# A change to a kernel

A Trainium2 kernel in raw Bass. Each change is traced through the code before it is run; then its result is given, and at the end why.

## The inputs

From the reference program:

~~~python
kernel_name = 'mk_xattn_ffn_d1_seqx_r2_4f4bd9'
~~~

The reference program's inputs, by name, type and shape:

~~~text
x: float32 [8, 512, 2048]
ctx_4096: float32 [8, 512, 2048]
L0_ffn_A_w: float32 [512, 2048]
L0_ffn_B_w: float32 [2048, 512]
L0_ffn_Wq_w: float32 [16, 2048]
L0_ffn_keys: float32 [64, 16]
~~~

## The kernel

This version passes the check below. Parts that the changes do not touch are left out, as marked.

~~~python
from contextlib import ExitStack
import numpy as np
import concourse.bass as bass
from concourse import mybir
F32 = mybir.dt.float32
F32R = mybir.dt.float32r
ALU = mybir.AluOpType
ACT = mybir.ActivationFunctionType
B, L, D = 8, 512, 2048
P = 128
CH = 512
GPB = D // CH
GROUPS = B * GPB
LT = L // P
CT = CH // P
# ... lines 16 to 20 left out
TOKENS = B * L
# ... lines 22 to 28 left out
def transform_tables():
    H = L // 2
# ... lines 31 to 36 left out
    fwd = []
    for par in range(2):
        th = 2 * pi * np.outer(p + 0.5, cyc[par]) / L
# ... lines 40 to 42 left out
        fwd += [c, s]
    no_mean = fwd[0].copy()
    no_mean[:, 0] = 0.0
    fwd.append(no_mean)
    for par in range(2):
        near = 2 * pi * np.outer(p + 0.5, neg[par]) / (2 * L)
        far = 2 * pi * np.outer(255 - p + 0.5, neg[par]) / (2 * L)
        fwd += [(cos(near) - cos(far)) / 2, (cos(near) + cos(far)) / 2,
                (sin(near) + sin(far)) / 2, (sin(near) - sin(far)) / 2]
    t = np.arange(L) + 0.5
    ones = -np.stack([sin(2 * pi * np.outer(t, neg[par]) / (2 * L)).sum(0) for par in range(2)], 1)
    evens, odds = [], []
    for par in range(2):
        even = 2.0 * cos(2 * pi * np.outer(cyc[par], np.arange(P + 1)) / L) / L
        odd = -2.0 * sin(2 * pi * np.outer(cyc[par], np.arange(P + 1)) / L) / L
        odd[:, 0] = 0.0
        if par == 0:
            even[0] = alt(np.arange(P + 1)) / L
# ... lines 61 to 67 left out
    for par in range(2):
        for fn in (cos, sin):
            for half in range(2):
# ... lines 71 to 73 left out
                m = fn(2 * pi * np.outer(near[half], f) / L)
# ... lines 75 to 83 left out
    for par in range(2):
        for fn in (cos, sin):
            for half in range(2):
                m = fn(2 * pi * np.outer(near[half], neg[par]) / (2 * L))
# ... lines 88 to 90 left out
    def both(fn, f, length):
        return [2.0 * fn(2 * pi * np.outer(f, n + 0.5) / length) / (2 * L) for n in (p, 255 - p)]
    cyc_cos, cyc_sin = ([both(fn, cyc[par], L) for par in range(2)] for fn in (cos, sin))
    neg_cos, neg_sin = ([both(fn, neg[par], 2 * L) for par in range(2)] for fn in (cos, sin))
    for half, n in enumerate((p, 255 - p)):
        cyc_cos[0][half][0] /= 2
        cyc_sin[0][half][0] = alt(n) / (2 * L)
# ... lines 98 to 103 left out
    return {
        "fwd": cat(fwd), "lags": cat(lags), "wts": cat(wts), "back": cat(back), "ones": cat([ones]),
        "ident": np.eye(P, dtype=np.float32),
    }
def build_program(nc, x, ctx, a_w, b_w, wq_w, keys, tables, out):
    with ExitStack() as st:
        place = [st]
        def sb(name, shape, dt=F32):
            return place[0].enter_context(nc.sbuf_tensor(name, shape, dt))
        def under(name, shape):
            with nc.sbuf_tensor(name, shape, F32) as buf:
                return buf
        def ps(name, shape):
            return place[0].enter_context(nc.psum_tensor(name, shape, F32))
        def sem(name):
            return st.enter_context(nc.semaphore(name))
        ident, pace = sb("ident", [P, P]), sb("pace", [P, 32])
        sum_x, square_x = sb("sum_x", [P, LT, GPB]), sb("square_x", [P, LT, GPB])
        total_x, near_mean = sb("total_x", [P, 4, LT]), sb("near_mean", [P, LT])
        bn_x, norm_x = sb("bn_x", [P, LT, GPB, 6]), [sb(f"norm_x{n}", [P, LT, 2]) for n in range(2)]
        rstd2, shift2 = sb("rstd2", [P, TT]), sb("shift2", [P, TT])
        early = ExitStack()
        place[0] = early
# ... lines 127 to 133 stand in the diff
        v_neg[1], v_cyc[1] = sb("v_neg1", [P, 6, CH]), sb("v_cyc1", [P, 6, CH])
        w_hi, w_lo = sb("w_hi", [P, LT, CH], F32R), sb("w_lo", [P, LT, CH], F32R)
        wts_hi, wts_lo = sb("wts_hi", [P, 16, P], F32R), sb("wts_lo", [P, 16, P], F32R)
        prod = sb("prod", [P, 2, 4, CH])
        r_f, back = sb("r_f", [P, 8, CH]), sb("back", [P, 12, P])
        att_sb = sb("att_sb", [P, 4, CH])
        ones, rstd, shift = sb("ones", [P, 2]), sb("rstd", [P, LT]), sb("shift", [P, LT])
        consts = sb("consts", [P, 1 + LT])
        top, exp_top = sb("top", [P, CT, 16]), sb("exp_top", [P, CT, TOPK])
        neg_max, exp_sum, inv_sum = sb("neg_max", [P, CT]), sb("exp_sum", [P, CT]), sb("inv_sum", [P, CT])
        evac_ps = [ps(f"evac{s}", [P, CH]) for s in range(2)]
        lag_ps = [ps(f"lag{s}", [P, L]) for s in range(2)]
        pair_ps = ps("pair", [P, 4, CH])
        early.close()
        place[0] = st
        rows = [sb(f"rows{n}", [P, D]) for n in range(2)]
        xin, cin = sb("xin", [P, D // 2]), sb("cin", [P, D // 2])
        a_in = under("a_in", [P, KD, NFFN])
        a_lo, a_hi = sb("a_lo", [P, KD, NFFN], F32R), sb("a_hi", [P, KD, NFFN], F32R)
        rows += [sb(f"rows{n}", [P, D]) for n in range(2, RING)]
        xn, xt, xt_full = sb("xn", [P, D]), sb("xt", [P, 2, KD, P], F32R), sb("xt_full", [P, 2, 4, P])
        wq, keys4, q_sb = sb("wq", [P, KD, 32]), sb("keys4", [P, EXPERTS]), sb("q_sb", [P, P])
        best, best_neg, best_exp = sb("best", [P, TOPE]), sb("best_neg", [P, 1]), sb("best_exp", [P, TOPE])
        gate_sum, gate_inv = sb("gate_sum", [P, 1]), sb("gate_inv", [P, 1])
        scores, rest = sb("scores", [P, EXPERTS]), sb("rest", [P, EXPERTS])
        score_exp, gate = sb("score_exp", [P, EXPERTS]), sb("gate", [P, EXPERTS])
        zg = sb("zg", [P, NFFN])
        zt_hi, zt_lo = sb("zt_hi", [P, KN, P], F32R), sb("zt_lo", [P, KN, P], F32R)
        b_in = under("b_in", [P, 4, KN, 512])
        b_lo, b_hi = sb("b_lo", [P, 4, KN, 512], F32R), sb("b_hi", [P, 4, KN, 512], F32R)
# ... lines 164 to 176 left out
        evac_ready, evac_act, evac_dve, minus_done = sem("evac_ready"), sem("evac_act"), sem("evac_dve"), sem("minus_done")
        dc_scaled, dc_ready, dc_put = sem("dc_scaled"), sem("dc_ready"), sem("dc_put")
        w_hi_done, w_lo_done = sem("w_hi_done"), sem("w_lo_done")
        pair_ready, prod_ready, add_done = sem("pair_ready"), sem("prod_ready"), sem("add_done")
        lag_ready, cos_copied, lag_folded, low_copied, corr_summed = (
            sem("lag_ready"), sem("cos_copied"), sem("lag_folded"), sem("low_copied"), sem("corr_summed"))
        topk_step, exp_done, inv_done, picked = sem("topk_step"), sem("exp_done"), sem("inv_done"), sem("picked")
        weighted, w_folded = sem("weighted"), sem("w_folded")
# ... lines 185 to 210 left out
        def at_group(arr, k, r, off):
            q, later = quarter(r, off)
            return arr[bass.ds(k + later, 1), :, :, q * CH:(q + 1) * CH].rearrange("o p j c -> (o p) j c")
        def turned(l):
            return (evac_ps[0][:], pair_ps[:, 2, :], pair_ps[:, 3, :], evac_ps[1][:])[l]
        def left_in(t):
            return evac_ps[t][:] if t < 2 else lag_ps[t - 2][:]
# ... lines 218 to 223 left out
        def evac_wt(i, n):
            return 12 * i + 4 + n - (8 if is_step(i, GROUPS) else 0)
        def pair_x(i, n):
            return n if is_step(i, 0) else 8 * i - 6 + n
        def pair_w(i, n):
            return 8 * i - 4 + n - (2 if is_step(i, GROUPS) else 0)
        def pair_out(i, n):
            return 8 * i + n - (2 if is_step(i, GROUPS) else 0)
        def prod_x(i, n):
            return n if is_step(i, 0) else 6 * i - 4 + n
        def prod_w(i, n):
            return 6 * i - 2 + n - (2 if is_step(i, GROUPS) else 0)
# ... lines 236 to 245 left out
        NORM_STEPS = LT + 1
        def steps(body):
            for i in range(GROUPS + 1):
                k, r = (i - 3) // GPB, (i - 3) % GPB
                body(k, r, i < GROUPS, i >= 1, i + 1 < GROUPS, k + 2 < B)
# ... lines 251 to 254 left out
        HALVES = (slice(0, D // 2), slice(D // 2, D))
# ... lines 256 to 277 left out
        def _(sp):
# ... lines 279 to 282 left out
            def load_last(k, r, off):
                q, later = quarter(r, off)
                row = ctx[bass.ds(k + later, 1), LAST_ROW:LAST_ROW + 1, q * CH:(q + 1) * CH].rearrange("o p c -> (o p) c")
                sp.dma_start(v_last[:], row.broadcast_to((P, CH))).then_inc(last_loaded, 16)
            def load_stat(k, r, dst, signal):
                sp.dma_start(dst, x_t[bass.ds(k + 2, 1), :, :, r * CH:(r + 1) * CH]
                             .rearrange("o p j c -> (o p) j c")).then_inc(signal, 16)
            for q, buf in enumerate((e[:], pick[:], p_f[:], r_f[:, 4:8, :])):
                load_stat(-2, q, buf, start_loaded[q])
            load_v(-1, 1, 0)
            sp.dma_start(fwd[:].rearrange("p n m -> p (n m)"), tables["fwd"]).then_inc(fwd_loaded, 16)
# ... lines 294 to 300 left out
            def body(k, r, a, b, f, s):
                i = 4 * k + 3 + r
                if i + 2 < GROUPS:
                    sp.wait_ge(pair_ready, pair_x(i, 1) + 1)
                    load_x(k, r, 2)
                if f:
                    sp.wait_ge(evac_ready, evac_neg(i, 3) + 1)
                    load_v(k, r, 1)
                    sp.wait_ge(dc_scaled, i + 1)
                    sp.wait_ge(evac_dve, 2 * i + 2)
                    load_last(k, r, 1)
                for g in (1, 2) if is_step(i, 0) else (3, 4) if is_step(i, 1) else (i + 3,):
                    if g < GPB * (B - 1):
                        sp.wait_ge(stat_used, LT * (g + 1))
                        load_stat(g // GPB - 1, g % GPB, stat_in[:], stat_loaded)
                if is_step(i, GROUPS - 1):
                    last_group(i)
                if is_step(i, GROUPS):
# ... lines 319 to 339 left out
            def last_group(i):
                sp.wait_ge(stored, 16 * GPB)
                sp.wait_ge(pair_ready, pair_x(i - 1, 1) + 1)
                sp.wait_ge(stat_used, LT * (1 + GPB * (B - 1)))
# ... lines 344 to 352 left out
                sp.wait_ge(dc_ready, i + 1)
# ... lines 354 to 356 left out
                sp.wait_ge(prod_ready, prod_w(i, 3) + 1)
# ... lines 358 to 360 left out
            def last_step(i):
# ... lines 362 to 365 left out
                sp.wait_ge(prod_ready, prod_w(i, 1) + 1)
# ... lines 367 to 379 left out
            def tile_step(u, k, r, a, b, f):
# ... lines 381 to 387 left out
                if is_step(u, 1):
                    sp.wait_ge(stored, 16 * GROUPS)
# ... lines 390 to 398 left out
        def _(pe):
# ... lines 400 to 425 left out
            def body(k, r, a, b, f, s):
                i = 4 * k + 3 + r
                def ctx_cyclic():
                    pe.wait_ge(v_ready, i + 1)
                    for n, fold in enumerate((0, 3, 2, 1)):
                        if n < 2:
                            if not is_step(i, 0):
                                pe.wait_ge(picked, CT * (i - 1) + n + 1)
                        else:
                            pe.wait_ge(evac_act, 6 * i + n - 1)
                        nc.tensor.matmul(evac_ps[n % 2][:], fwd[:, n, :], vf[:, fold, :], start=True, stop=True).then_inc(evac_ready, 1)
                def x_spectrum(n):
                    if n == 0:
                        pe.wait_ge(x_ready, i + 1)
                    if is_step(i, 1):
                        pe.wait_ge(prod_ready, prod_x(0, n) + 1)
                    elif not is_step(i, 0):
                        if n == 0:
                            pe.wait_ge(even_copied, i - 1)
                        else:
                            pe.wait_ge(att_done, i - 1)
# ... lines 447 to 454 stand in the diff
                            pe.wait_ge(evac_dve, 2 * i + 1)
                        t = 5 + 4 * (n // 2) + 2 * (n % 2)
                        first, second = (3, 1) if n % 2 == 0 else (0, 2)
                        nc.tensor.matmul(evac_ps[n % 2][:], fwd[:, t, :], vf[:, first, :], start=True, stop=False)
                        nc.tensor.matmul(evac_ps[n % 2][:], fwd[:, t + 1, :], vf[:, second, :], start=False, stop=True).then_inc(evac_ready, 1)
                def turn_weights():
                    if is_step(i, 1):
                        pe.wait_ge(tables_loaded, 16 * 5)
                    pe.wait_ge(w_folded, W_FOLDS * i)
                    for l in range(LT):
                        if l == 0 and a:
                            pe.wait_ge(evac_act, 6 * i + 6)
                        elif l == 1 and a:
                            pe.wait_ge(prod_ready, prod_x(i, 1) + 1)
                        elif l == 1:
                            pe.wait_ge(att_done, i - 1)
                        elif l == 3 and a:
                            pe.wait_ge(evac_dve, 2 * i + 2)
                        for t in range(CT):
                            last = nc.tensor.transpose(turned(l)[:, t * P:(t + 1) * P], pick[:, t, l * P:(l + 1) * P], ident[:])
                        last.then_inc(evac_ready, 1)
                def corr(tiles):
                    if is_step(i, 0):
                        pe.wait_ge(tables_loaded, 16 * 5)
                    pe.wait_ge(add_done, prod_x(i, 1) + 1)
                    for t in tiles:
                        if t >= 2:
# ... lines 482 to 487 stand in the diff
                            last = nc.tensor.matmul(lag_ps[t % 2][:, cols], p_f[:, row, ch], lags[:, cols], start=True, stop=True)
                        last.then_inc(lag_ready, 1)
                def weights_spectrum(n):
                    blk = W_BLOCKS[n]
                    if n >= 2:
                        pe.wait_ge(prod_ready, prod_w(i, n - 2) + 1)
                    elif a:
                        pe.wait_ge(prod_ready, prod_x(i, n) + 1)
                    elif n == 0:
                        pe.wait_ge(even_copied, i - 1)
                    else:
                        pe.wait_ge(att_done, i - 1)
                    if is_step(i, 1) and n == 0:
                        pe.wait_ge(tables_split, SPLITS)
                    cos_in, sin_in = (0, 2) if blk < 2 else (2, 0)
                    for part, first in sorted(enumerate((cos_in, sin_in)), key=lambda pf: pf[1]):
                        if n == 0:
                            pe.wait_ge(w_lo_done, LT * (i - 1) + first + 2)
                        for h in range(2):
                            t = 4 * blk + 2 * part + h
                            last = split_mm(pair_ps[:, 2 * (n % 2) + part, :], wts_hi[:, t, :], wts_lo[:, t, :],
                                            w_hi[:, first + h, :], w_lo[:, first + h, :], h == 0, h == 1)
                    last.then_inc(pair_ready, 1)
                def out_row(bank, n):
                    row = ((5, 7, 0), (4, 6, 1), (5, 7, 2), (4, 6, 3))[bank][n]
                    return nc.tensor.matmul(pair_ps[:, bank, :], back[:, 3 * bank + n, :], r_f[:, row, :], start=n == 0, stop=n == 2)
# ... lines 514 to 521 stand in the diff
                    corr((0, 1))
                if b:
                    for n in range(4):
                        weights_spectrum(n)
                if is_step(i, GROUPS):
                    turn_tile(0, 0)
                    turn_tile(0, 1)
                if a:
                    corr((2, 3))
                if b:
                    pe.wait_ge(prod_ready, prod_w(i, 2) + 1)
                    pe.wait_ge(add_done, prod_w(i, 1) + 1)
                    for bank in (0, 1):
                        out_row(bank, 0)
                        out_row(bank, 1)
                    pe.wait_ge(prod_ready, prod_w(i, 3) + 1)
# ... lines 538 to 540 left out
                    if is_step(i, GROUPS):
# ... lines 542 to 547 left out
                    if is_step(i, GROUPS):
# ... lines 549 to 554 left out
            def tile_step(u, k, r, a, b, f):
# ... lines 556 to 558 left out
                if b:
                    if is_step(u, 1):
                        pe.wait_ge(att_done, GROUPS)
# ... lines 562 to 608 left out
        def _(dve):
# ... lines 610 to 614 left out
            def statistics(src, q, n, tiles=range(LT)):
# ... lines 616 to 619 left out
            def means(m):
                for j in range(LT):
                    nc.vector.bn_aggr(norm_x[0][:, j, :], bn_x[:, j, :, :].rearrange("p g s -> p (g s)")).then_inc(norm_step, 1)
            def later_means(m):
                mean, var = norm_x[0][:, :, 0], norm_x[0][:, :, 1]
                sums, squares, off, off_square = (total_x[:, n, :] for n in range(4))
                done = 4 * (m - 1)
                dve.wait_ge(stat_used, LT * (GPB * m + 1))
                nc.vector.tensor_reduce(sums, sum_x[:], mybir.AxisListType.X, ALU.add).then_inc(mean_step, 1)
                nc.vector.tensor_reduce(squares, square_x[:], mybir.AxisListType.X, ALU.add).then_inc(mean_step, 1)
                dve.wait_ge(mean_step, done + 2)
                nc.vector.scalar_tensor_tensor(off, sums, 1.0 / D, near_mean[:], ALU.mult, ALU.add).then_inc(mean_step, 1)
                dve.wait_ge(norm_ready, NORM_OPS * m)
                nc.vector.tensor_scalar(mean, sums, 1.0 / D, None, ALU.mult).then_inc(norm_step, 1)
                dve.wait_ge(mean_step, done + 3)
                nc.vector.tensor_tensor(off_square, off, off, ALU.mult).then_inc(mean_step, 1)
                dve.wait_ge(mean_step, done + 4)
                nc.vector.scalar_tensor_tensor(var, squares, 1.0 / D, off_square, ALU.mult, ALU.subtract).then_inc(norm_step, LT - 1)
            def first_normalizers():
# ... lines 639 to 646 left out
                nc.vector.scalar_tensor_tensor(rstd[:], near, 1.5, root, ALU.add, ALU.mult).then_inc(norm_ready, 2)
                dve.wait_ge(norm_ready, 4)
                nc.vector.tensor_tensor(shift[:], mv[:, :, 0], rstd[:], ALU.mult).then_inc(norm_ready, 1)
            def first_fold():
                xf = xfs[0]
                for n in range(2):
                    dve.wait_ge(normed, 2 * n + 2)
                    nc.vector.tensor_tensor(half_fold[:, n, :], xf[:, 2 * n, :], xf[:, 2 * n + 1, :], ALU.add)
# ... lines 655 to 657 left out
                nc.vector.tensor_tensor(xf[:, 0:2, :], half_fold[:, 0:4:2, :], half_fold[:, 1:4:2, :], ALU.add)
# ... lines 659 to 663 left out
            for q, buf in enumerate((e[:], pick[:], p_f[:], r_f[:, 4:8, :])):
                dve.wait_ge(start_loaded[q], 16)
                statistics(buf, q, 0 if q == GPB - 1 else None)
            hold(stat_used, LT)
# ... lines 668 to 677 left out
            def tile_low(t, q):
                dve.wait_ge(tp_hi, tp_at(t, q) + 1)
                part = slice(4 * q, 4 * q + 4)
# ... lines 681 to 686 left out
            def tile_mean(t):
# ... lines 688 to 690 left out
                nc.vector.tensor_scalar(root2, mean2[:, 1:2], EPS, None, ALU.add).then_inc(stat2_step, 1)
            def tile_normalizer(t):
# ... lines 693 to 700 left out
                nc.vector.scalar_tensor_tensor(rstd2[:, col], root2, 1.5, near2, ALU.add, ALU.mult).then_inc(norm2_ready, 1)
# ... lines 702 to 704 left out
            def body(k, r, a, b, f, s):
                i = 4 * k + 3 + r
                cur, before = (r + 1) % 2, r % 2
                def products(idx, pair, vs, plus_one):
                    c_ps, s_ps = (pair_ps[:, 2 * pair + part, :].unsqueeze(1).broadcast_to((P, 2, CH)) for part in range(2))
                    slot = prod[:, pair, :, :]
                    if not (isinstance(idx, int) and idx < 2):
                        dve.wait_ge(add_done, idx - 1)
                    if plus_one:
                        nc.vector.scalar_tensor_tensor(slot[:, 0:2, :], c_ps, 1.0, vs[:, 0:2, :], ALU.add, ALU.mult)
                    else:
                        nc.vector.tensor_tensor(slot[:, 0:2, :], c_ps, vs[:, 0:2, :], ALU.mult)
                    nc.vector.tensor_tensor(slot[:, 2:4, :], s_ps, vs[:, 1:3, :], ALU.mult).then_inc(prod_ready, 1)
                def evac_sin(n):
                    dve.wait_ge(evac_ready, evac_neg(i, 2 * n + 1) + 1)
                    if n == 0:
                        if is_step(i, 0):
                            dve.wait_ge(tables_loaded, 16 * 5)
# ... lines 723 to 728 stand in the diff
                            cos_in = e[:, t, 0:2 * P].rearrange("p (s n) -> p s n", n=P)[:, :, 1:]
                            cos_ps, sin_ps = (lag_ps[t % 2][:, h * 2 * P:(h + 1) * 2 * P].rearrange("p (s n) -> p s n", n=P)[:, :, 1:]
                                              for h in range(2))
                            if not second:
                                dve.wait_ge(cos_copied, CT * i + t + 1)
                                op = nc.vector.tensor_tensor(cos_ps, cos_in, sin_ps, ALU.add)
                            else:
                                dve.wait_ge(lag_folded, corr_at(i, t, 0))
                                op = nc.vector.tensor_tensor(sin_ps, cos_in, sin_ps, ALU.subtract)
                            op.then_inc(lag_folded, 1)
                    for second in (0, 1):
                        for t in tiles:
                            high = lag_ps[t % 2][:].rearrange("p (h s n) -> p h s n", s=2, n=P)[:, :, 0, :]
                            low, total = (e[:, t, h * 2 * P:(h + 1) * 2 * P].rearrange("p (h n) -> p h n", n=P) for h in (1, 0))
                            if not second:
                                dve.wait_ge(low_copied, CT * i + t + 1)
                                op = nc.vector.tensor_tensor(total, high, low, ALU.add)
# ... lines 746 to 749 left out
                def topk(t, stage):
# ... lines 751 to 756 left out
                    elif stage == 2:
                        op = nc.vector.match_replace(pick[:, t, :], top[:, t, 0:8], e[:, t, :], NEG)
                    elif stage == 3:
                        hold(topk_step, topk_at(i, t, 2))
                        op = nc.vector.max(top[:, t, 8:16], pick[:, t, :])
# ... lines 762 to 764 left out
                    else:
# ... lines 766 to 768 left out
                        op = nc.vector.match_replace(left_in(t), top[:, t, 8:16], pick[:, t, :], NEG)
                    op.then_inc(topk_step, 1)
                def choose(t):
# ... lines 772 to 774 left out
                    nc.vector.scalar_tensor_tensor(e[:, t, :], left_in(t), NEG, e[:, t, :],
                                                   ALU.is_equal, ALU.mult).then_inc(picked, 1)
                def topk_stages(pair, stages):
                    for stage in stages:
                        for t in pair:
                            topk(t, stage)
                def choose_last():
                    topk_stages((2, 3), (4, 5))
                    for t in (2, 3):
                        choose(t)
                if a:
                    for n in range(2):
                        dve.wait_ge(pair_ready, pair_x(i, n) + 1)
                        dve.wait_ge(evac_act, 6 * i + 2 * n + 2)
# ... lines 789 to 794 stand in the diff
                        nc.vector.tensor_tensor(wts_lo[:].rearrange("p n m -> p (n m)"),
                                                r_f[:, 0:4, :].rearrange("p n c -> p (n c)"),
                                                wts_hi[:].rearrange("p n m -> p (n m)").bitcast(F32),
                                                ALU.subtract).then_inc(tables_split, 1)
                last_step = is_step(i, GROUPS)
                if b:
                    for l in range(LT):
                        dve.wait_ge(w_hi_done, LT * (i - 1) + l + 1)
                        nc.vector.tensor_tensor(w_lo[:, l, :], turned(l), w_hi[:, l, :].bitcast(F32),
# ... lines 804 to 811 stand in the diff
                    tile_mean(0)
                if b:
                    for n in range(4):
                        blk = W_BLOCKS[n]
                        dve.wait_ge(pair_ready, pair_w(i, n) + 1)
                        if n == 0:
                            dve.wait_ge(minus_done, 4 * i)
                            dve.wait_ge(evac_act, 6 * i)
                            dve.wait_ge(evac_dve, 2 * i)
# ... lines 821 to 827 stand in the diff
                if last_step:
                    tile_low(0, 0)
                    tile_low(0, 1)
                    part_low(0)
                    tile_low(0, 2)
                    tile_low(0, 3)
                    part_low(1)
                    part_low(2)
                if a:
                    topk_stages((0, 1), range(6))
                    for t in (0, 1):
                        choose(t)
                    sums_of((2, 3))
                    topk_stages((2, 3), range(4))
                if is_step(i, GROUPS - 1):
                    choose_last()
                if b:
                    dve.wait_ge(even_copied, i)
                    dve.wait_ge(pair_ready, pair_out(i, 1) + 1)
                    nc.vector.tensor_tensor(att_sb[:, 0:2, :], att_sb[:, 2:4, :], pair_ps[:, 2:4, :], ALU.add)
                    nc.vector.tensor_tensor(att_sb[:, 2:4, :], att_sb[:, 2:4, :], pair_ps[:, 2:4, :], ALU.subtract).then_inc(att_done, 1)
                if a and not is_step(i, GROUPS - 1):
# ... lines 850 to 857 left out
            def tile_step(u, k, r, a, b, f):
# ... lines 859 to 891 left out
                def add_out(q):
                    if b:
                        cols = slice(q * 512, (q + 1) * 512)
                        dve.wait_ge(out_ready, out_at(u - 1, q) + 1)
                        nc.vector.scalar_tensor_tensor(rows[r][:, cols], out_ps[q % 2][:], SCALING, rows[r][:, cols],
                                                       ALU.mult, ALU.add).then_inc(out_taken, 1)
# ... lines 898 to 923 left out
        def _(act):
            def norm(k, r, off, tiles, src=None):
                for j in tiles:
                    t = slice(j, j + 1)
                    part = xfs[(3 + r + off) % 2][:, j, :]
                    nc.scalar.activation(part, part if src is None else src[:, j, :], ACT.Identity, bias=shift[:, t], scale=rstd[:, t]).then_inc(normed, 1)
            def norm_inputs(k, r, off):
                g = 4 * k + 3 + r + off
                act.wait_ge(x_loaded[g % 2], 16 * (g // 2))
                act.wait_ge(norm_ready, NORM_OPS * (k + quarter(r, off)[1]) + NORM_OPS)
            def row_sums(g):
                act.wait_ge(stat_loaded, 16 * (g + 1))
                if g % GPB == 0 and g > 0:
                    act.wait_ge(norm_step, NORM_STEPS * (g // GPB) + LT)
                for j in range(LT):
                    nc.scalar.activation(stat_in[:, j, :], stat_in[:, j, :], ACT.Copy,
                                         accum_out=sum_x[:, j, g % GPB:g % GPB + 1]).then_inc(stat_summed, 1)
                if g % GPB == 0:
                    act.wait_ge(stat_summed, LT * (g + 1))
                    nc.scalar.activation(near_mean[:], sum_x[:, :, 0], ACT.Copy, scale=-1.0 / CH).then_inc(near_done, 1)
            def row_squares(g):
                act.wait_ge(stat_summed, LT * (g + 1))
                act.wait_ge(near_done, g // GPB + 1)
                for j in range(LT):
                    nc.scalar.activation(stat_in[:, j, :], stat_in[:, j, :], ACT.Square, bias=near_mean[:, j:j + 1],
                                         accum_out=square_x[:, j, g % GPB:g % GPB + 1]).then_inc(stat_used, 1)
            def root(m):
                mv, y = norm_x
                act.wait_ge(norm_step, NORM_STEPS * m + LT)
                nc.scalar.activation(y[:, :, 0], mv[:, :, 1], ACT.Identity, bias=consts[:, 0:1], scale=-0.5).then_inc(root_done, 1)
                nc.scalar.activation(mv[:, :, 0], mv[:, :, 0], ACT.Copy, scale=-1.0).then_inc(root_done, 1)
                act.wait_ge(root_done, 3 * m + 1)
                nc.scalar.activation(y[:, :, 1], y[:, :, 0], ACT.Sqrt, scale=-2.0).then_inc(root_done, 1)
            def part_high(n):
                act.wait_ge(part_loaded[n], 16)
                nc.scalar.activation(part_of(n, a_hi, b_hi), part_of(n, a_in, b_in), ACT.Copy).then_inc(part_hi, 1)
            def tile_high(t, q):
# ... lines 961 to 964 left out
                nc.scalar.activation(xt_full[:, q % 2, :, :], tp_ps[q % 2][:], ACT.Copy).then_inc(tp_full, 1)
                act.wait_ge(tp_full, n + 1)
                nc.scalar.activation(xt[:, 0, 4 * q:4 * q + 4, :], xt_full[:, q % 2, :, :], ACT.Copy).then_inc(tp_hi, 1)
# ... lines 968 to 970 left out
            def norm_tile(t, slot):
                act.wait_ge(norm2_ready, 2 * t + 2)
                col = bass.ds(t, 1)
                nc.scalar.activation(xn[:], rows[slot][:], ACT.Identity, bias=shift2[:, col],
                                     scale=rstd2[:, col]).then_inc(xn_ready, 1)
# ... lines 976 to 979 left out
            norm(-1, 1, 0, range(LT), e)
            norm(-1, 1, 1, range(LT), pick)
            def body(k, r, a, b, f, s):
                i = 4 * k + 3 + r
                cur, before = (r + 1) % 2, r % 2
                def evac_from(bank, n, dst):
                    act.wait_ge(evac_ready, n + 1)
                    nc.scalar.activation(dst, evac_ps[bank][:], ACT.Copy).then_inc(evac_act, 1)
                def minus(dst, src, n):
                    act.wait_ge(evac_act, n)
                    nc.scalar.activation(dst, src, ACT.Copy, scale=-1.0).then_inc(minus_done, 1)
                def weigh(g, t):
# ... lines 992 to 997 stand in the diff
                        nc.scalar.activation(e[:, t, 0:2 * P], lag_ps[t % 2][:, 0:2 * P], ACT.Copy).then_inc(cos_copied, 1)
                    for t in tiles:
                        act.wait_ge(lag_folded, corr_at(i, t, 1))
                        nc.scalar.activation(e[:, t, 2 * P:L].rearrange("p (h n) -> p h n", n=P),
                                             lag_ps[t % 2][:].rearrange("p (h s n) -> p h s n", s=2, n=P)[:, :, 1, :],
                                             ACT.Copy).then_inc(low_copied, 1)
                def big_exp(g, t):
                    act.wait_ge(topk_step, topk_at(g, t, 2))
                    nc.scalar.activation(e[:, t, :], e[:, t, :], ACT.Exp, bias=neg_max[:, t:t + 1]).then_inc(exp_done, 1)
                def top_exp(g, t):
                    act.wait_ge(topk_step, topk_at(g, t, 3))
                    nc.scalar.activation(exp_top[:, t, :], top[:, t, 0:TOPK], ACT.Exp, bias=neg_max[:, t:t + 1],
                                         accum_out=exp_sum[:, t:t + 1]).then_inc(exp_done, 1)
                if a:
                    if b and not is_step(i, 1):
                        act.wait_ge(prod_ready, prod_w(i - 1, 3) + 1)
                    for part in range(2):
                        evac_from(part, evac_cyc(i, part), v_cyc[cur][:, part, :])
                if b and a:
                    for t in (2, 3):
                        big_exp(i - 1, t)
                    for t in (2, 3):
                        top_exp(i - 1, t)
                if a:
                    for part in range(2):
                        evac_from(part, evac_cyc(i, 2 + part), v_cyc[cur][:, 3 + part, :])
                    for n in range(2):
                        minus(v_cyc[cur][:, 3 * n + 2, :], v_cyc[cur][:, 3 * n, :], 6 * i + 2 * n + 1)
# ... lines 1026 to 1037 stand in the diff
                if is_step(i, 0):
                    act.wait_ge(tables_loaded, 16 * 5)
                    nc.scalar.activation(wts_hi[:].rearrange("p n m -> p (n m)"),
                                         r_f[:, 0:4, :].rearrange("p n c -> p (n c)"), ACT.Copy).then_inc(tables_split, 1)
                if b:
                    for l in range(LT):
                        act.wait_ge(evac_ready, evac_wt(i, l) + 1)
                        nc.scalar.activation(w_hi[:, l, :], turned(l), ACT.Copy).then_inc(w_hi_done, 1)
                if a:
# ... lines 1047 to 1053 stand in the diff
                    row_sums(0)
                    row_squares(0)
                elif is_step(i, 1):
                    row_sums(2)
                    row_squares(2)
# ... lines 1059 to 1064 stand in the diff
                    part_high(1)
                    tile_root(0)
                    act.wait_ge(lag_ready, CT * GROUPS)
                    part_high(2)
                    act.wait_ge(prod_ready, prod_w(i, 1) + 1)
                    norm_tile(0, 0)
                    act.wait_ge(w_folded, W_FOLDS * GROUPS)
                    part_high(3)
                if b:
                    act.wait_ge(add_done, prod_w(i, 2) + 1)
                    act.wait_ge(dc_ready, i)
                    nc.scalar.activation(r_f[0:1, 0, :], v_cyc[before][0:1, 0, :], ACT.Copy).then_inc(dc_put, 1)
                if a:
                    for t in (0, 1):
                        big_exp(i, t)
                    for t in (0, 1):
                        top_exp(i, t)
# ... lines 1082 to 1087 stand in the diff
                if is_step(i, GROUPS - 1):
                    for t in (2, 3):
                        big_exp(i, t)
                    for t in (2, 3):
# ... lines 1092 to 1097 stand in the diff
                    for q in range(3):
                        tile_high(0, q)
                if b:
                    act.wait_ge(pair_ready, pair_out(i, 0) + 1)
                    if not is_step(i, 1):
                        act.wait_ge(stored, 16 * (i - 1))
                    nc.scalar.activation(att_sb[:, 2:4, :], pair_ps[:, 0:2, :], ACT.Copy).then_inc(even_copied, 1)
                if is_step(i, GROUPS):
                    tile_high(0, 3)
            steps(body)
            def tile_step(u, k, r, a, b, f):
                if a:
                    act.wait_ge(q_ready, 4 * u + 4)
                    if b:
                        act.wait_ge(sc_ready, u)
                    nc.scalar.activation(q_sb[:], sc_ps[:, 0:P], ACT.Copy).then_inc(q_copied, 1)
# ... lines 1114 to 1118 left out
                if b:
# ... lines 1120 to 1122 left out
                    nc.scalar.activation(zt_hi[:], zt_ps[:], ACT.Copy).then_inc(zt_hi_done, 1)
# ... lines 1124 to 1130 left out
                if not b:
                    act.wait_ge(pair_ready, pair_out(GROUPS, 1) + 1)
# ... lines 1133 to 1138 left out
                if not b:
                    part_high(5)
                    act.wait_ge(stored, 16 * GROUPS)
# ... lines 1142 to 1147 left out
        def _(pool):
            def begin_fold_x(g):
                xf = xfs[g % 2]
                pool.wait_ge(normed, LT * g + LT)
# ... lines 1152 to 1155 left out
                nc.gpsimd.tensor_tensor(half_fold[:, 0:2, :], xf[:, 0:4:2, :], xf[:, 1:4:2, :], ALU.add)
                nc.gpsimd.tensor_tensor(half_fold[:, 2:4, :], xf[:, 0:4:2, :], xf[:, 1:4:2, :], ALU.subtract).then_inc(x_half, 1)
            def end_fold_x(g):
                xf = xfs[g % 2]
                pool.wait_ge(x_half, g + 1)
                nc.gpsimd.tensor_tensor(xf[:, 0:2, :], half_fold[:, 0:4:2, :], half_fold[:, 1:4:2, :], ALU.add)
                nc.gpsimd.tensor_tensor(xf[:, 2:4, :], half_fold[:, 0:4:2, :], half_fold[:, 1:4:2, :], ALU.subtract).then_inc(x_ready, 1)
            def begin_fold_v(g):
                pool.wait_ge(v_loaded, 16 * g + 16)
                pool.wait_ge(x_ready, g + 1)
                nc.gpsimd.tensor_tensor(half_fold[:, 0:2, :], vf[:, 0:4:2, :], vf[:, 1:4:2, :], ALU.add)
            def end_fold_v(g):
                nc.gpsimd.tensor_tensor(half_fold[:, 2:4, :], vf[:, 0:4:2, :], vf[:, 1:4:2, :], ALU.subtract).then_inc(v_half, 1)
                pool.wait_ge(v_half, g + 1)
                nc.gpsimd.tensor_tensor(vf[:, 0:2, :], half_fold[:, 0:4:2, :], half_fold[:, 1:4:2, :], ALU.add)
                nc.gpsimd.tensor_tensor(vf[:, 2:4, :], half_fold[:, 0:4:2, :], half_fold[:, 1:4:2, :], ALU.subtract).then_inc(v_ready, 1)
            def add_products(idx, slot, dst):
                pool.wait_ge(prod_ready, idx + 1)
                nc.gpsimd.tensor_tensor(dst, prod[:, slot, 0:2, :], prod[:, slot, 2:4, :], ALU.add).then_inc(add_done, 1)
            def fold_w(g, t):
                pool.wait_ge(weighted, CT * g + t + 1)
                lag = e[:, t, :].rearrange("p (s h n) -> p s h n", h=2, n=P)
                up, down = lag[:, :, 0, 1:], lag[:, :, 1, 1:]
                sums, rests = (pick[:, t, h * 2 * P:(h + 1) * 2 * P].rearrange("p (s n) -> p s n", n=P)[:, :, 1:] for h in range(2))
                nc.gpsimd.tensor_tensor(sums, up, down, ALU.add).then_inc(w_folded, 1)
# ... lines 1181 to 1187 stand in the diff
            def normalizers(m):
                mv, y = norm_x
                near, root = y[:, :, 0], y[:, :, 1]
                ready = NORM_OPS * m
                pool.wait_ge(norm_step, NORM_STEPS * (m + 1))
                nc.gpsimd.tensor_tensor(near, near, root, ALU.mult).then_inc(norm_ready, 1)
                pool.wait_ge(norm_ready, ready + 1)
                nc.gpsimd.tensor_tensor(near, near, root, ALU.mult).then_inc(norm_ready, 1)
                pool.wait_ge(norm_ready, ready + 2)
                nc.gpsimd.tensor_tensor(near, near, consts[:, 1:1 + LT], ALU.add).then_inc(norm_ready, 1)
                pool.wait_ge(norm_ready, ready + 3)
                nc.gpsimd.tensor_tensor(rstd[:], near, root, ALU.mult).then_inc(norm_ready, 1)
                pool.wait_ge(norm_ready, ready + 4)
                nc.gpsimd.tensor_tensor(shift[:], mv[:, :, 0], rstd[:], ALU.mult).then_inc(norm_ready, 1)
            def add_half(t, k, j, h):
                slot = j % RING
                half = rows[slot][:, HALVES[h]]
                first, second, op = (half, cin[:], ALU.add if slot in (0, 3) else ALU.subtract)
# ... lines 1206 to 1212 left out
                nc.gpsimd.tensor_tensor(half, xin[:], half, ALU.add).then_inc(x2_added, 1)
            nc.gpsimd.memset(consts[:, 0:1], -0.5 * EPS).then_inc(consts_set, 1)
            nc.gpsimd.memset(consts[:, 1:1 + LT], 1.5).then_inc(consts_set, 1)
            pool.wait_ge(v_loaded, 16)
            first = prod[:, 1, :, :]
            nc.gpsimd.tensor_tensor(first[:, 0:2, :], vf[:, 0:4:2, :], vf[:, 1:4:2, :], ALU.add)
            nc.gpsimd.tensor_tensor(first[:, 2:4, :], vf[:, 0:4:2, :], vf[:, 1:4:2, :], ALU.subtract).then_inc(v_half, 1)
            pool.wait_ge(v_half, 1)
            nc.gpsimd.tensor_tensor(vf[:, 0:2, :], first[:, 0:4:2, :], first[:, 1:4:2, :], ALU.add)
# ... lines 1222 to 1224 left out
            def body(k, r, a, b, f, s):
                i = 4 * k + 3 + r
                if b:
                    for t in (0, 1):
                        fold_w(i - 1, t)
                if f and b:
                    begin_fold_x(i + 1)
                if b:
                    for t in (2, 3):
                        fold_w(i - 1, t)
                if is_step(i, GROUPS):
                    add_half(1, 0, 1, 0)
                if a:
                    if not is_step(i, 0):
# ... lines 1239 to 1247 stand in the diff
                    if b:
                        end_fold_x(i + 1)
                    begin_fold_v(i + 1)
                if b:
                    if not is_step(i, 1):
                        pool.wait_ge(pair_ready, pair_out(i - 1, 1) + 1)
# ... lines 1254 to 1260 stand in the diff
                    add_half(0, 0, 0, 1)
                if is_step(i, GROUPS):
                    add_half(1, 0, 1, 1)
                if f:
                    end_fold_v(i + 1)
            steps(body)
            def tile_step(u, k, r, a, b, f):
                if later_tile(u):
                    for h in range(2):
                        add_half(u + 2, k, 3 + r, h)
            each_tile(pool, tile_step)
_INS = ["x", "ctx_4096", "L0_ffn_A_w", "L0_ffn_B_w", "L0_ffn_Wq_w", "L0_ffn_keys"]
# ... lines 1273 to 1286 left out
def kernel(**inputs):
# ... lines 1288 to 1300 left out
    out = nc.dram_tensor("out_0_dram", (B, L, D), _mybir.dt.float32, kind="ExternalOutput").ap()
# ... lines 1302 to 1304 left out
~~~

## The check

Each version is built for the chip and then run in the instruction-level simulator with its race detector on. The run must end, and the outputs must be finite and agree with the reference within bounds. A version can fail by a data race, a semaphore race, a deadlock, NaN or inf, wrong values, a read of memory that it has not written, or a refusal by the build. The simulator fills memory that was never written with NaN and refuses most reads of bytes that still belong to an earlier tile.

## Change 1, to the kernel above

~~~diff
--- before.py
+++ after.py
@@ -127,7 +127,7 @@
         xfs, v_cyc, v_neg = [None, None], [None, None], [None, None]
         xfs[0], half_fold, stat_in = sb("xf0", [P, 4, CH]), sb("half_fold", [P, 4, CH]), sb("stat_in", [P, LT, CH])
         xfs[1], vf = sb("xf1", [P, 4, CH]), sb("vf", [P, 4, CH])
-        fwd, v_last, dc_last = sb("fwd", [P, 13, P]), sb("v_last", [P, CH]), sb("dc_last", [1, CH])
+        fwd, v_last = sb("fwd", [P, 13, P]), sb("v_last", [P, CH])
         v_cyc[0], v_neg[0] = sb("v_cyc0", [P, 6, CH]), sb("v_neg0", [P, 6, CH])
         p_f, lags = sb("p_f", [P, 4, CH]), sb("lags", [P, L])
         e, pick = sb("e", [P, CT, L]), sb("pick", [P, CT, L])
@@ -447,8 +447,8 @@
                     for part, (t, fold) in enumerate(((4, 0), (1, 3)) if n == 0 else ((2, 2), (3, 1))):
                         last = nc.tensor.matmul(pair_ps[:, 2 * n + part, :], fwd[:, t, :], xfs[i % 2][:, fold, :], start=True, stop=True)
                     last.then_inc(pair_ready, 1)
-                def ctx_negacyclic():
-                    for n in range(4):
+                def ctx_negacyclic(blocks):
+                    for n in blocks:
                         if n < 3:
                             pe.wait_ge(evac_act, 6 * i + 3 + n)
                         else:
@@ -482,6 +482,8 @@
                             pe.wait_ge(corr_summed, corr_at(i, t - 2, 1))
                         elif not is_step(i, 0):
                             pe.wait_ge(picked, CT * (i - 1) + 3 + t)
+                        if t == 0:
+                            pe.wait_ge(dc_ready, i + 1)
                         ch = slice(t * P, (t + 1) * P)
                         for cols, row in ((slice(0, P), 0), (slice(P, 2 * P), 2), (slice(2 * P, 3 * P + 1), 3),
                                           (slice(3 * P + 1, L), 1)):
@@ -514,8 +516,9 @@
                 if a:
                     ctx_cyclic()
                     x_spectrum(0)
+                    ctx_negacyclic((0,))
                     x_spectrum(1)
-                    ctx_negacyclic()
+                    ctx_negacyclic((1, 2, 3))
                 if b:
                     turn_weights()
                 if a:
@@ -723,6 +726,10 @@
                         dve.wait_ge(last_loaded, 16 * (i + 1))
                     nc.vector.scalar_tensor_tensor(v_neg[cur][:, 3 * n + 1, :], v_last[:], ones[:, n:n + 1], evac_ps[1][:],
                                                    ALU.mult, ALU.add).then_inc(evac_dve, 1)
+                def add_constant():
+                    dve.wait_ge(dc_scaled, i + 1)
+                    dc = v_cyc[cur][0:1, 0, :]
+                    nc.vector.tensor_tensor(dc, dc, lag_ps[0][0:1, :], ALU.add).then_inc(dc_ready, 1)
                 def sums_of(tiles):
                     for second in (0, 1):
                         for t in tiles:
@@ -789,6 +796,9 @@
                         dve.wait_ge(minus_done, 4 * i + n + 1)
                         products(prod_x(i, n), n, v_cyc[cur][:, 3 * n:3 * n + 3, :], False)
                     evac_sin(0)
+                    if s and r == 3:
+                        later_means(k + 2)
+                    add_constant()
                     evac_sin(1)
                     if is_step(i, 0):
                         dve.wait_ge(tables_split, 1)
@@ -804,8 +814,6 @@
                                                 ALU.subtract).then_inc(w_lo_done, 1)
                 if a:
                     sums_of((0, 1))
-                if s and r == 3:
-                    later_means(k + 2)
                 if last_step:
                     half_statistics(0, 0, 0)
                     half_statistics(0, 0, 1)
@@ -821,7 +829,7 @@
                             dve.wait_ge(dc_ready, i)
                         vs = (v_cyc if blk < 2 else v_neg)[before][:, 3 * (blk % 2):3 * (blk % 2) + 3, :]
                         products(prod_w(i, n), n % 2, vs, blk < 2)
-                        if n == 1 and s and r == 3:
+                        if n == 0 and s and r == 3:
                             invert(k + 2)
                         if n == 0 and last_step:
                             tile_normalizer(0)
@@ -992,6 +1000,10 @@
                     act.wait_ge(inv_done, CT * g + t + 1)
                     act.wait_ge(picked, CT * g + t + 1)
                     nc.scalar.activation(e[:, t, :], e[:, t, :], ACT.Copy, scale=inv_sum[:, t:t + 1]).then_inc(weighted, 1)
+                def middle_copy(g, t):
+                    both = slice(t, t + 2)
+                    act.wait_ge(weighted, CT * g + t + 2)
+                    nc.scalar.activation(pick[:, both, 0:L:2 * P], e[:, both, 2 * P::-2 * P], ACT.Copy).then_inc(w_folded, 1)
                 def lag_copies(tiles):
                     for t in tiles:
                         act.wait_ge(lag_ready, CT * i + t + 1)
@@ -1026,12 +1038,13 @@
                 if b and a:
                     for t in (2, 3):
                         weigh(i - 1, t)
+                    middle_copy(i - 1, 2)
                 if a:
                     evac_from(0, evac_neg(i, 0), v_neg[cur][:, 0, :])
                     act.wait_ge(last_loaded, 16 * (i + 1))
                     if not is_step(i, 0):
-                        act.wait_ge(dc_ready, i)
-                    nc.scalar.activation(dc_last[:], v_last[0:1, :], ACT.Copy, scale=float(L)).then_inc(dc_scaled, 1)
+                        act.wait_ge(picked, CT * (i - 1) + 3)
+                    nc.scalar.activation(lag_ps[0][0:1, :], v_last[0:1, :], ACT.Copy, scale=float(L)).then_inc(dc_scaled, 1)
                     minus(v_neg[cur][:, 2, :], v_neg[cur][:, 0, :], 6 * i + 5)
                     evac_from(0, evac_neg(i, 2), v_neg[cur][:, 3, :])
                     minus(v_neg[cur][:, 5, :], v_neg[cur][:, 3, :], 6 * i + 6)
@@ -1047,7 +1060,7 @@
                     lag_copies((0, 1))
                 if s and r == 3:
                     root(k + 2)
-                if i + 2 < GROUPS:
+                if i + 2 < GROUPS and r != 3:
                     norm_inputs(k, r, 2)
                     norm(k, r, 2, range(LT))
                 if is_step(i, 0):
@@ -1059,6 +1072,9 @@
                 if i > 0 and i + 2 < GPB * (B - 1):
                     row_sums(i + 2)
                     row_squares(i + 2)
+                if i + 2 < GROUPS and r == 3:
+                    norm_inputs(k, r, 2)
+                    norm(k, r, 2, range(LT))
                 if is_step(i, GROUPS):
                     act.wait_ge(prod_ready, prod_w(i - 1, 3) + 1)
                     part_high(0)
@@ -1082,6 +1098,7 @@
                     lag_copies((2, 3))
                     for t in (0, 1):
                         weigh(i, t)
+                    middle_copy(i, 0)
                 if is_step(i, 0):
                     row_sums(1)
                     row_squares(1)
@@ -1092,6 +1109,7 @@
                         top_exp(i, t)
                     for t in (2, 3):
                         weigh(i, t)
+                    middle_copy(i, 2)
                 if is_step(i, GROUPS):
                     act.wait_ge(prod_ready, prod_w(i, 3) + 1)
                     act.wait_ge(dc_put, i)
@@ -1181,7 +1199,6 @@
                 nc.gpsimd.tensor_tensor(rests, up, down, ALU.subtract).then_inc(w_folded, 1)
                 if t % 2 == 1:
                     both = slice(t - 1, t + 1)
-                    nc.gpsimd.tensor_copy(pick[:, both, 0:L:2 * P], e[:, both, 2 * P::-2 * P]).then_inc(w_folded, 1)
                     up, down = e[:, both, P:P + 1], e[:, both, 3 * P:3 * P + 1]
                     nc.gpsimd.tensor_tensor(pick[:, both, P:P + 1], up, down, ALU.add).then_inc(w_folded, 1)
                     nc.gpsimd.tensor_tensor(pick[:, both, 3 * P:3 * P + 1], up, down, ALU.subtract).then_inc(w_folded, 1)
@@ -1239,9 +1256,6 @@
                         pool.wait_ge(lag_ready, CT * i)
                     for n in range(2):
                         add_products(prod_x(i, n), n, p_f[:, 2 * n:2 * n + 2, :])
-                    pool.wait_ge(dc_scaled, i + 1)
-                    dc = v_cyc[(r + 1) % 2][0:1, 0, :]
-                    nc.gpsimd.tensor_tensor(dc, dc, dc_last[:], ALU.add).then_inc(dc_ready, 1)
                 if is_step(i, GROUPS - 1):
                     add_half(0, 0, 0, 0)
                 if f:
@@ -1254,7 +1268,7 @@
                     for n in range(4):
                         blk = W_BLOCKS[n]
                         add_products(prod_w(i, n), n % 2, r_f[:, 2 * blk:2 * blk + 2, :])
-                        if n == 1 and s and r == 3:
+                        if n == 0 and s and r == 3:
                             pool.wait_ge(normed, LT * (i + 2))
                             normalizers(k + 2)
                 if is_step(i, GROUPS - 1):
~~~

### Trace

1. The diff in order:
   - `dc_last` ([1, CH], 2 KiB per partition) goes, so later early buffers move down.
   - `ctx_negacyclic` takes block numbers; block 0 now precedes `x_spectrum(1)`.
   - `corr` gains a `dc_ready` wait at t=0.
   - DVE gains `add_constant`, which reads `lag_ps[0]` row 0 and writes `v_cyc[cur]` row 0. `later_means` moves earlier, and `invert` moves to n=0.
   - ACT gains `middle_copy` on `pick`/`e` with `w_folded`. `dc_scaled` now marks a write to `lag_ps[0]`. The `norm` of r=3 moves behind `row_squares`.
   - Pool loses the middle copy and the constant add, and runs `normalizers` at n=0.

2. PE reorder. The moved block increments only `evac_ready` and `x_spectrum` only `pair_ready`, so each sequence keeps its order. Block 0 waits `evac_act` 6i+3, meaning bank 0 has been emptied of cyclic block 2. At i=5 that is 33, the third ACT evacuation of the step. ACT reaches it after `big_exp`/`top_exp` of group 4, which need only topk stages 2 and 3, issued in DVE step 4. Nothing there needs `x_spectrum(1)` of step 5, so no cycle arises. Blocks 1, 2, 3 keep 6i+4, 6i+5 and `evac_dve` 2i+1.

3. Who still uses `lag_ps[0]` when ACT writes its row 0? `left_in(2)` is `lag_ps[0]`, read last by `choose(2)`, whose increment is number 4(i-1)+3 of `picked`. ACT waits `picked, CT * (i - 1) + 3`: 3 at i=1, 19 at i=5, 123 at i=31. `choose(3)` may still run, but reads `lag_ps[1]`, another tensor and bank. At i=0 the printed lines show no earlier user; the preambles are left out. fp32 output from ACT to PSUM is legal.

4. Does DVE read before PE overwrites? `add_constant` waits `dc_scaled, i + 1`, reads the row and increments `dc_ready`. PE `corr` at t=0 waits `dc_ready, i + 1` before its first matmul into that bank. Tile t=2 follows on the same queue. The add has one PSUM input and one SBUF input, which the Trainium skill's PSUM page permits. PE, ACT and DVE each enter this bank behind a semaphore, so no bank collision is left.

5. `v_cyc[cur][0:1, 0, :]` is written by DVE now. Its earlier readers are `products` n=0 (same DVE queue, a read before a write) and ACT `minus` of row 0. `products` n=0 waits `minus_done, 4 * i + n + 1`, the completion of exactly that minus; the evacuation that wrote the row is covered by `evac_act` 6i+2. Later readers are DVE weight products in step i+1 with `dve.wait_ge(dc_ready, i)` and ACT's `r_f` copy with `act.wait_ge(dc_ready, i)`. Both are fenced.

6. Can `dc_scaled` and `dc_ready` form a cycle? ACT needs block 0, `last_loaded`, and the weighing of group i-1; DVE has already issued the choices. DVE stands between `evac_sin(0)` and `evac_sin(1)`. PE block 3 needs `evac_dve` 2i+1, given by `evac_sin(0)`, and its `corr` comes later. No loop. `load_last` still waits both `dc_scaled` and `evac_dve` 2i+2, so `v_last` lives through `evac_sin(1)`.

7. `middle_copy`, group g, t=0 then 2. It reads columns 256 and 0 of `e` and writes columns 0 and 256 of `pick`. It waits `weighted` 4g+2 or 4g+4, the completion of both scalings, so the same-engine read is fenced. Pool writes 1..127, 129..255, 257..383, 385..511, then 128 and 384, disjoint from it. DVE's last read of `pick` precedes `picked`, which `weigh` waited for.

8. `w_folded` now has two incrementing engines. Is any wait ambiguous? Per group Pool gives 8 + 4 = 12 and ACT gives 2, so 14 as before. PE waits for the full `W_FOLDS * i`. Could an increment of group i fill in for group i-1? `middle_copy(i, 0)` follows `lag_copies((2, 3))`, which needs `corr((2, 3))`, issued behind `turn_weights` on PE; Pool's fold waits `weighted` from that same place. So none arrives before the wait passes. The other printed wait takes the final total. Every group has both copies: pair 2 in step i+1, or in step 31 for the last group.

9. Overwriting `e` by the next `lag_copies` follows `lag_ready`, hence PE's `w_folded` wait; ACT's own read is ahead in its queue as well.

10. Statistics at i=2 (k=-1, m=1). `later_means` waits `stat_used` 4·5=20: preamble 4, plus groups 0..3. Groups 2 and 3 are squared in ACT step 1, so the wait is met without step 2. At i=26, m=7, the wait covers groups through 27, and group 27 was squared in step 25. `s` implies `a`, so moving the call inside the branch loses nothing.

11. The moved `norm` at i=2. ACT first does `row_sums(4)`, whose wait is `norm_step` 5·1+4=9, met by `later_means(1)`; `sum_x` and `near_mean` are therefore already read. Then `norm_inputs` needs `normalizers(1)`. Pool runs it after `add_products(prod_w(2, 0))` and waits `normed` 4·4=16, reached in step 1. `invert` follows DVE's n=0 products and depends on `root`, which ACT issued before. PE's first weight spectrum needs the `w_hi` copies, also ahead on ACT. No cycle. `rstd` is overwritten only after the 16 norms that read its old value.

12. Layout. Measured from `xf0`, `v_last` ends at 48.5 KiB; everything after moves 2 KiB lower under the late buffers. Could a late DMA now land on a still-live neighbour? `rows0`, `rows1`, `xin` and `cin` cover 0..24 KiB, below the shift. For `a_in` and beyond, the sizes `NFFN`, `RING` and the load waits are left out, as are lines 354 to 356 behind `dc_ready`. No printed line shows an unfenced overlap, though the possibility stays open.

13. Forecast: the riskiest new access is ACT's write into `lag_ps[0]`, closed by `act.wait_ge(picked, CT * (i - 1) + 3)` before it and `pe.wait_ge(dc_ready, i + 1)` after it. Counts and values agree throughout. The remaining doubt is a data race from the shifted overlay in the last steps. A pass is expected.

Verdict before the run: it passes the check (chance of passing: 77 in 100).

### Result

The version failed with a data race.

~~~text
RaceCondition: Single-core race (core 0)
WRITE(v_cyc0) without proper synchronization with prior op READ(v_cyc0) which is DVE instruction #34, but this WRITE is only synchronized with DVE instructions through #33.
Prior Instruction I-7366 : DVE TensorTensor wait:S[minus_done]>=1 out=[dt.float32@prod_set:[[4096, 128], [1, 1024]]] in=[dt.float32@pair_set:[[2048, 128], [0, 2], [1, 512]], dt.float32@v_cyc0_set:[[3072, 128], [1, 1024]]] op=AluOpType.mult 
Current Instruction I-7378 : DVE TensorTensor wait:S[dc_scaled]>=1 out=[dt.float32@v_cyc0_set:[[3072, 1], [1, 512]]] in=[dt.float32@v_cyc0_set:[[3072, 1], [1, 512]], dt.float32@lag0_set:[[512, 1], [1, 512]]] op=AluOpType.add  update:S[dc_ready]++1
~~~

## Trying a fix

The message sets DVE's write in `add_constant` (I-7378, waiting `dc_scaled` 1) against DVE's earlier read of `v_cyc0` (I-7366, instruction #34). That read is the first multiply of `products` for n=0 in step 0: it waits `minus_done` 1 and reads rows 0 and 1, and the write changes row 0 on partition 0. The write is ordered only behind DVE's instructions through #33, so queue order does not count as completion. Before the change, Pool did this add after `add_products` had waited `prod_ready`; the move to DVE dropped that cover. The repair needs a wait for `prod_x(i, 0) + 1` of `prod_ready`, given by the second multiply of n=0, behind the read. Products n=1 read rows 3 to 5, so their count is not needed. `middle_copy` has its `weighted` wait.

~~~diff
--- before.py
+++ after.py
@@ -728,4 +728,5 @@
                                                    ALU.mult, ALU.add).then_inc(evac_dve, 1)
                 def add_constant():
+                    dve.wait_ge(prod_ready, prod_x(i, 0) + 1)
                     dve.wait_ge(dc_scaled, i + 1)
                     dc = v_cyc[cur][0:1, 0, :]
~~~

The awaited increment belongs to an instruction behind the read on DVE, so the write now follows its completion in every step. The counts are 1 at step 0 and 6i-3 later. Both producers stand earlier in the same queue, so the wait adds no cycle, and it adds no increment. What remains is a second fault that the early stop hid, mainly in the late buffers over the shifted early ones or the moved statistics, whose lines are partly left out. Chance of passing: 80 in 100.

The patched version failed with a data race.

~~~text
RaceCondition: Single-core race (core 0)
WRITE(xn) without proper synchronization with prior op READ(v_cyc1) which is DVE instruction #2682, but this WRITE is only synchronized with DVE instructions through #2681.
Prior Instruction I-12490 : DVE TensorScalarPtr wait:S[add_done]>=189 out=[dt.float32@prod_set:[[4096, 128], [1, 1024]]] in=[dt.float32@pair_set:[[2048, 128], [0, 2], [1, 512]], 1, dt.float32@v_cyc1_set:[[3072, 128], [1, 1024]]] op0=AluOpType.add reverse0=False op1=AluOpType.mult reverse1=False apply_transpose=False is_tensor_scalar_addr=False is_scalar_tensor_tensor=True is_tensor_tensor_scan=False negate_second_output=False 
[cut]
~~~

### A second try, on top of the first

The first race is gone; another that it hid now shows. `add_done` 189 means product 190, which is `prod_w(32, 2)`: DVE instruction #2682 reads two rows of `v_cyc1`. ACT's `norm_tile(0, 0)` writes `xn` after `prod_w(32, 1) + 1`, covering DVE only through #2681; the cut hides the current instruction. From the printed shapes, `v_cyc1` started at 112.5 KiB and now starts at 110.5, because `dc_last` is gone. The late buffers did not move, so `xn` likely spans 104 to 112 KiB and newly meets it. A later wait at `norm_tile` would cure only this pair, while the shift changes every late overlap with buffers behind `v_last`, several fenced in left-out lines. The repair must restore the 2 KiB offset; the constant add stays on DVE and in PSUM.

~~~diff
--- before.py
+++ after.py
@@ -128,5 +128,5 @@
         xfs[0], half_fold, stat_in = sb("xf0", [P, 4, CH]), sb("half_fold", [P, 4, CH]), sb("stat_in", [P, LT, CH])
         xfs[1], vf = sb("xf1", [P, 4, CH]), sb("vf", [P, 4, CH])
-        fwd, v_last = sb("fwd", [P, 13, P]), sb("v_last", [P, CH])
+        fwd, v_last, dc_last = sb("fwd", [P, 13, P]), sb("v_last", [P, CH]), sb("dc_last", [1, CH])
         v_cyc[0], v_neg[0] = sb("v_cyc0", [P, 6, CH]), sb("v_neg0", [P, 6, CH])
         p_f, lags = sb("p_f", [P, 4, CH]), sb("lags", [P, L])
~~~

Every early buffer returns to the address for which the late waits were written, so `xn` again ends below `v_cyc1`. The space total is that of the kernel before the change, and no semaphore count or queue order moves. The reserved row is simply unused. The remaining risk is a late write over `e` or `pick` whose fence covered Pool's middle copy but does not cover ACT's `middle_copy` for the last group. Chance of passing: 85 in 100.

The patched version passed the check.

The pass confirms both patches together; the offset alone was never run, nor was the patched version run on a chip. The wait cures the first race. The offset cures the second by keeping the old overlap, and gives up the 2 KiB saved. "The repair must restore the 2 KiB offset" is too strong: moving `norm_tile(0, 0)` behind ACT's `r_f` copy, with `act.wait_ge(dc_put, i)` before it, would order the reported pair. The span of `xn` and the fences in left-out lines were guesses.

## Why change 1 failed

The deciding rule comes from the first message: queue order on DVE is not a completion proof, even for a read followed by a write. Before the change the read was covered by `pool.wait_ge(prod_ready, idx + 1)`.

The second race follows another rule: where SBUF buffers share bytes over time, a compute write to the later one is safe only if a wait or an explicit drain puts it behind every earlier user of the bytes it really covers. `act.wait_ge(prod_ready, prod_w(i, 1) + 1)` sufficed while `xn` stayed off the rows that the n = 2 products read. The smaller early region changed what that wait had to cover.

On a chip harm is unlikely (not run) for the first race. The Trainium skill's TensorE page calls VectorE strict FIFO, and its VectorE page finds one intervening DVE op enough for the stale read-after-write cases it measured. Here the sine product, both n = 1 products and `evac_sin(0)` intervene. It measures no write-after-read.

The trace in hindsight. Step 5 went wrong. It closed the readers of the row with "`products` n=0 (same DVE queue, a read before a write)" and then ended "Both are fenced", which spoke only of the later readers. Issue order was taken for completion order.

Neither ACT's path to `dc_scaled` nor `evac_sin(0)`, which waits for `evac_ready` from PE, carries a proof of these products. Step 1 listed the move as "the constant add" without the waits above it.

Step 6 checked the same semaphores for a cycle and for the life of `v_last`, not for this read. Step 9 also leans on ACT's queue, but there the chain through `w_folded` and `lag_ready` does prove the read complete. The counts in steps 2, 3, 8, 10 and 11 recount correctly.

Step 12's doubt about the overlay was justified: the second run showed a race of that kind, and the patched version removes it by putting the offset back. The step looked for a late DMA on a live neighbour; the write that failed was to `xn`, by ACT's `norm_tile(0, 0)`, whose fence stands in the printed lines, although the place of `xn` rests on left-out sizes. Step 13 kept this doubt, but named ACT's write into `lag_ps[0]` as the riskiest access; the access that failed first was the DVE write of `v_cyc[cur]` row 0.

To carry over. When an in-place update moves from one engine to another, list every earlier reader of the bytes, including those on the new engine, and find a completion wait for each. Include the waits that the old place inherited from the instructions before it. When a buffer is removed from a region that later buffers reuse, recheck each overlap behind it, since the existing waits were chosen for the old addresses.
